# A change to a kernel

A Trainium2 kernel in raw Bass. Each change is traced through the code before it is run; then its result is given, and at the end why.

## The inputs

From the reference program:

~~~python
kernel_name = 'mk_prb_d1_jaxref_r4_a898a2'
~~~

The reference program's inputs, by name, type and shape:

~~~text
L0_attn_x: float32 [2, 1024, 1024]
L0_attn_wq: float32 [1024, 1024]
L0_attn_wk: float32 [1024, 1024]
L0_attn_wv: float32 [1024, 1024]
L0_attn_wo: float32 [1024, 1024]
L0_ffn_W_q: int32 [524288]
L0_ffn_scale: float32 [16384]
L0_ffn_zero: float32 [16384]
~~~

## The kernel

This version passes the check below. Parts that the changes do not touch are left out, as marked.

~~~python
from contextlib import ExitStack
import concourse.bass as bass
from concourse import mybir
F32 = mybir.dt.float32
F16 = mybir.dt.float16
I32 = mybir.dt.int32
ALU = mybir.AluOpType
ACT = mybir.ActivationFunctionType
AX = mybir.AxisListType
RMAX = bass.bass_isa.ReduceOp.max
P = 128
B, S, D = 2, 1024, 1024
H, HD = 32, 32
TOK = B * S
IC = D // P
TT = TOK // P
QT = S // P
PAIRS = B * H
GROUP = 64
NG = D // GROUP
VW = 2 * HD + 1
EPS = 1e-5
XN_SCALE = 2.0 ** 10
W_TOP = 2.0 ** 14
QK_SCALE = 2.0 ** -23
V_SCALE = 2.0 ** -20
MAX_SCALE = 2.0 ** -15
MASKED = 2.0 ** 60
KEY_ORDER = [0, 1, 7, 2, 6, 3, 5, 4]
BLOCKS = [(j, t) for j in KEY_ORDER for t in range(j, QT)]
SLOT = {jt: n for n, jt in enumerate(BLOCKS)}
UNIT = 4
UNITS = len(BLOCKS) // UNIT
CHUNK = 3
CHUNKS = UNITS // CHUNK
CW = CHUNK * UNIT * P
SEGMENTS = [(t, 0, 512, False) for t in range(4, QT)] + \
           [(t, 0, (t + 1) * P, True) for t in range(4)] + \
           [(t, 512, (t - 3) * P, True) for t in range(4, QT)]
NSEG = len(SEGMENTS)
SEGMENTS_AFTER_UNIT = [(0, 1), (2,), (3,), (4, 5), (6,), (7,), (8, 9), (10,), (11,)]
# ... lines 42 to 50 left out
def wait(eng, sem, value):
    if isinstance(value, int) and value <= 0:
        return
    eng.wait_ge(sem, value)
def held(eng, value):
    return value if isinstance(value, int) else eng.snap(value)
def build(nc, x, wq, wk, wv, wo, w_packed, w_scale, w_zero, cos_t, sin_t, out):
    q_scr = nc.dram_tensor("q_scr", (B, H, 2, HD, S), F16, kind="Internal").ap()
    k_scr = nc.dram_tensor("k_scr", (B, H, 2, HD, S), F16, kind="Internal").ap()
    v_scr = nc.dram_tensor("v_scr", (B, H, 2, P, 4 * VW), F16, kind="Internal").ap()
    y_scr = nc.dram_tensor("y_scr", (TT, P, D), F32, kind="Internal").ap()
    o_scr = nc.dram_tensor("o_scr", (B * IC, P, 2, S), F16, kind="Internal").ap()
    x_tiles = x.rearrange("b (t p) d -> (b t) p d", p=P)
    out_tiles = out.rearrange("b (t p) d -> (b t) p d", p=P)
    with ExitStack() as whole:
        def sb(ctx, name, shape, dt):
            return ctx.enter_context(nc.sbuf_tensor(name, shape, dt))
        def sem(name):
            return whole.enter_context(nc.semaphore(name))
        banks = [whole.enter_context(nc.psum_tensor(f"bank{i}", [P, 512], F32)) for i in range(8)]
# ... lines 71 to 73 left out
        w_up = sb(whole, "w_up", [P, 5], F32)
# ... lines 75 to 78 left out
        xnT_h = sb(whole, "xnT_h", [P, IC, TOK], F16)
        xnT_l = sb(whole, "xnT_l", [P, IC, TOK], F16)
        def pow2_scales(dve, chain, c0, c1):
            cs = slice(c0, c1)
            chain(nc.vector.tensor_scalar(w_pow2[:, cs], w_absmax[:, cs], 1e-30, None, ALU.max))
            chain(nc.vector.tensor_scalar(w_pow2[:, cs].bitcast(I32), w_pow2[:, cs].bitcast(I32),
                                          0x7F800000, None, ALU.bitwise_and))
            chain(nc.vector.reciprocal(w_up[:, cs], w_pow2[:, cs]))
            chain(nc.vector.tensor_scalar(w_up[:, cs], w_up[:, cs], W_TOP, None, ALU.mult))
            chain(nc.vector.tensor_scalar(w_down[:, cs], w_pow2[:, cs], 1.0 / W_TOP, None, ALU.mult))
        step1 = ExitStack()
        with step1:
            GT = 4
            w_raw = sb(step1, "w_raw", [P, IC, D], F32)
            wv_h = sb(step1, "wv_h", [P, IC, D], F16)
            wv_l = sb(step1, "wv_l", [P, IC, D], F16)
            xt = sb(step1, "xt", [P, 2, GT, D], F32)
            xh = sb(step1, "xh", [P, 2, D], F16)
            xl = sb(step1, "xl", [P, 2, D], F16)
            stats = sb(step1, "stats", [P, GT, 2, 6], F32)
            mv = sb(step1, "mv", [P, GT, 2], F32)
            sd = sb(step1, "sd", [P, GT], F32)
            ve = sb(step1, "ve", [P, GT], F32)
            rstd = sb(step1, "rstd", [P, GT], F32)
            tmp = sb(step1, "tmp", [P, GT], F32)
            shift = sb(step1, "shift", [P, GT], F32)
            v_st = sb(step1, "v_st", [P, 2, H, GT * VW], F16)
            wmx = sb(step1, "wmx", [P, 16], F32)
# ... lines 107 to 134 left out
            with nc.Block("norm_v") as block:
                @block.sync
                def _(sp):
                    wv_view = wv.rearrange("(c p) n -> p c n", p=P)
                    for c in range(4):
                        sp.dma_start(w_raw[:, 2 * c:2 * c + 2, :], wv_view[:, 2 * c:2 * c + 2, :]).then_inc(s_wv[c], 16)
                    for k in range(2):
                        sp.dma_start(xt[:, k], x_tiles[GT * k:GT * k + GT].rearrange("t p d -> p t d")).then_inc(s_x[k], 16)
                    wait(sp, s_wh, IC)
                    wait(sp, s_wl, IC)
                    for n in range(12):
                        if n >= 4:
                            wait(sp, s_bgm, n - 3)
                        sp.dma_start(w_raw[:, 2 * (n % 4):2 * (n % 4) + 2, :], slab_view[n]).then_inc(s_bg[n % 4], 16)
                        if n % 6 == 5:
                            k = n // 6
                            wait(sp, s_xl, GT * (k + 1))
                            sp.dma_start(xt[:, k], x_tiles[GT * (k + 2):GT * (k + 3)].rearrange("t p d -> p t d")).then_inc(s_x[k], 16)
                @block.gpsimd
                def _(pool):
                    pool.memset(ident[:], 0.0).then_inc(s_id, 1)
                    pool.wait_ge(s_id, 1)
                    pool.affine_select(out=ident[:], in_=ident[:], compare_op=ALU.not_equal, fill=1.0, base=0,
                                       pattern=[[-1, P]], channel_multiplier=1).then_inc(s_id, 1)
                    for k in range(2):
                        for h in range(GT):
                            pool.memset(v_st[:, k, :, (h + 1) * VW - 1:(h + 1) * VW], 1.0).then_inc(s_id, 1)
                    pool.wait_ge(s_wmax, 1)
                    pool.partition_all_reduce(w_absmax[:, 2:3], wmx[:, 4:5], P, RMAX).then_inc(s_wall, 1)
                    for it in range(NT1):
                        wait(pool, s_vh, 8 * (it + 1))
                        wait(pool, s_vl, 8 * (it + 1))
                        if it == 0:
                            pool.wait_ge(s_id, 2 + 2 * GT)
                        pool.dma_start(v_scr[it // 2, :, it % 2].rearrange("h p c -> p h c"), v_st[:, it % 2]).then_inc(s_vw[it % 2], 16)
                    pool.wait_ge(s_bgm, 13)
                    pool.partition_all_reduce(wmx[:, 13:16], wmx[:, 13:16], P, RMAX).then_inc(s_all4, 1)
                    for k in range(2):
                        wait(pool, s_vw[k], 32)
                @block.scalar
                def _(act):
                    act.wait_ge(s_wup, 1)
                    for c in range(IC):
                        act.activation(wv_h[:, c, :], w_raw[:, c, :], ACT.Copy, scale=w_up[:, 2:3]).then_inc(s_wh, 1)
                    def v_high(t):
                        for n in range(2):
                            wait(act, s_v, 2 * t + n + 1)
                            k, r = (t // GT) % 2, t % GT
                            if t >= 2 * GT and n == 0 and r == 0:
                                wait(act, s_vw[k], 16)
                            act.activation(v_st[:, k, 16 * n:16 * n + 16, r * VW:r * VW + HD],
                                           banks[4 + 2 * (t % 2) + n][:].rearrange("p (h d) -> p h d", d=HD),
                                           ACT.Copy, scale=V_SCALE).then_inc(s_vh, 1)
                    for it in range(NT1):
                        act.wait_ge(s_var, it + 1)
                        act.activation(sd[:], ve[:], ACT.Sqrt).then_inc(s_sd, 1)
                        act.wait_ge(s_rs, it + 1)
                        for r in range(GT):
                            t = it * GT + r
                            wait(act, s_tr, 2 * (t - 1))
                            act.activation(xh[:, t % 2], xt[:, it % 2, r], ACT.Identity, bias=shift[:, r:r + 1],
                                           scale=rstd[:, r:r + 1]).then_inc(s_xh, 1)
                            act.wait_ge(s_tr, 2 * t + 1)
                            act.activation(xnT_h[:, :, t * P:(t + 1) * P],
                                           banks[0 + 2 * (t % 2)][:].bitcast(F16).rearrange("p (c s) -> p c s", s=P),
                                           ACT.Copy).then_inc(s_th, 1)
                            if t >= 1:
                                v_high(t - 1)
                    v_high(TT - 1)
                @block.vector
                def _(dve):
                    done = [0]
                    def chain(ins):
                        done[0] += 1
                        ins.then_inc(s_chain, 1)
                        dve.wait_ge(s_chain, done[0])
                    for c in range(4):
                        dve.wait_ge(s_wv[c], 16)
                        chain(nc.vector.tensor_reduce(wmx[:, c:c + 1], w_raw[:, 2 * c:2 * c + 2, :], AX.XY, ALU.max,
                                                      apply_absolute_value=True))
                    nc.vector.tensor_reduce(wmx[:, 4:5], wmx[:, 0:4], AX.X, ALU.max).then_inc(s_wmax, 1)
                    def split_wv():
                        dve.wait_ge(s_wall, 1)
                        pow2_scales(dve, chain, 2, 3)
                        chain(nc.vector.tensor_copy(tmp[:, 0:1], w_up[:, 2:3]))
                        nc.vector.tensor_copy(tmp[:, 1:2], w_up[:, 2:3]).then_inc(s_wup, 1)
                        for c in range(IC):
                            dve.wait_ge(s_wh, c + 1)
                            nc.vector.scalar_tensor_tensor(wv_l[:, c, :], w_raw[:, c, :], w_up[:, 2:3], wv_h[:, c, :],
                                                           ALU.mult, ALU.subtract).then_inc(s_wl, 1)
                    def v_low(t):
                        for n in range(2):
                            dve.wait_ge(s_vh, 2 * t + n + 1)
                            k, r = (t // GT) % 2, t % GT
                            nc.vector.scalar_tensor_tensor(
                                v_st[:, k, 16 * n:16 * n + 16, r * VW + HD:r * VW + 2 * HD],
                                banks[4 + 2 * (t % 2) + n][:].rearrange("p (h d) -> p h d", d=HD), V_SCALE,
                                v_st[:, k, 16 * n:16 * n + 16, r * VW:r * VW + HD],
                                ALU.mult, ALU.subtract).then_inc(s_vl, 1)
                    slab = [0]
                    def slab_max():
                        n = slab[0]
                        if n < 12:
                            slab[0] += 1
                            dve.wait_ge(s_bg[n % 4], 16 * (n // 4 + 1))
                            nc.vector.tensor_reduce(wmx[:, n:n + 1], w_raw[:, 2 * (n % 4):2 * (n % 4) + 2, :], AX.XY,
                                                    ALU.max, apply_absolute_value=True).then_inc(s_bgm, 1)
                    for it in range(NT1):
                        dve.wait_ge(s_x[it % 2], 16 * (it // 2 + 1))
                        for r in range(GT):
                            for k in range(2):
                                ins = nc.vector.bn_stats(stats[:, r, k, :], xt[:, it % 2, r, 512 * k:512 * k + 512])
                        chain(ins)
                        for r in range(GT):
                            ins = nc.vector.bn_aggr(mv[:, r, :], stats[:, r, :, :].rearrange("p a b -> p (a b)"))
                        chain(ins)
                        if it == 0:
                            split_wv()
                        nc.vector.tensor_scalar(ve[:], mv[:, :, 1], EPS, None, ALU.add).then_inc(s_var, 1)
                        dve.wait_ge(s_var, it + 1)
                        dve.wait_ge(s_sd, it + 1)
                        chain(nc.vector.reciprocal(rstd[:], sd[:]))
                        chain(nc.vector.tensor_tensor(tmp[:], ve[:], rstd[:], ALU.mult))
# ... lines 258 to 261 left out
                        chain(nc.vector.tensor_tensor(tmp[:], mv[:, :, 0], rstd[:], ALU.mult))
                        nc.vector.tensor_scalar(shift[:], tmp[:], -1.0, None, ALU.mult).then_inc(s_rs, 1)
                        dve.wait_ge(s_rs, it + 1)
                        for r in range(GT):
                            t = it * GT + r
                            dve.wait_ge(s_xh, t + 1)
                            chain(nc.vector.tensor_scalar(xt[:, it % 2, r], xt[:, it % 2, r], rstd[:, r:r + 1],
                                                          shift[:, r:r + 1], ALU.mult, ALU.add))
                            wait(dve, s_tr, 2 * (t - 1))
                            nc.vector.tensor_tensor(xl[:, t % 2], xt[:, it % 2, r], xh[:, t % 2],
                                                    ALU.subtract).then_inc(s_xl, 1)
                            dve.wait_ge(s_tr, 2 * t + 2)
                            nc.vector.tensor_copy(xnT_l[:, :, t * P:(t + 1) * P],
                                                  banks[1 + 2 * (t % 2)][:].bitcast(F16).rearrange("p (c s) -> p c s", s=P)
                                                  ).then_inc(s_tl, 1)
                            if t >= 1:
                                v_low(t - 1)
                            slab_max()
                    v_low(TT - 1)
                    dve.wait_ge(s_bgm, 12)
                    for w in range(3):
# ... lines 283 to 295 left out
                def _(pe):
                    pe.wait_ge(s_id, 2)
                    def v_product(t):
                        if t == 0:
                            pe.wait_ge(s_wh, IC)
                            pe.wait_ge(s_wl, IC)
                        pe.wait_ge(s_th, t + 1)
                        pe.wait_ge(s_tl, t + 1)
                        for n in range(2):
                            wait(pe, s_vl, 2 * (t - 2) + n + 1)
                            acc = banks[4 + 2 * (t % 2) + n]
                            cols = slice(512 * n, 512 * n + 512)
                            for c in range(IC):
                                hi, lo = xnT_h[:, c, t * P:(t + 1) * P], xnT_l[:, c, t * P:(t + 1) * P]
                                pe.matmul(acc[:], hi, wv_h[:, c, cols], start=(c == 0), stop=False)
                                pe.matmul(acc[:], hi, wv_l[:, c, cols], start=False, stop=False)
                                ins = pe.matmul(acc[:], lo, wv_h[:, c, cols], start=False, stop=(c == IC - 1))
                            ins.then_inc(s_v, 1)
                    for t in range(TT):
                        for part, ready, read, bank in ((xh, s_xh, s_th, 0), (xl, s_xl, s_tl, 1)):
                            pe.wait_ge(ready, t + 1)
                            wait(pe, read, t - 1)
                            dst = banks[bank + 2 * (t % 2)][:].bitcast(F16)
                            for c in range(IC):
                                ins = pe.transpose(dst[:, c * P:(c + 1) * P], part[:, t % 2, c * P:(c + 1) * P], ident[:])
                            ins.then_inc(s_tr, 1)
                        if t >= 1:
                            v_product(t - 1)
                    v_product(TT - 1)
        step2 = ExitStack()
        with step2:
            HG = 8
            NGRP = H // HG
# ... lines 329 to 347 left out
            TC = TOK // 512
            CH = 2 * TC
            with nc.Block("qk") as block:
                @block.sync
                def _(sp):
                    sp.dma_start(cosb[:], cos_t).then_inc(s_tab, 16)
                    sp.dma_start(sinb[:], sin_t).then_inc(s_tab, 16)
                    views = [w.rearrange("(c p) n -> p c n", p=P) for w in (wq, wk)]
                    def load(g):
                        for w in range(2):
                            if not isinstance(g, int) or g > 0:
                                wait(sp, s_qwl, 2 * (g - 1) + w + 1)
                            sp.dma_start(raw[:, w], views[w][:, :, bass.ds(g * 256, 256)]).then_inc(s_raw[w], 16)
                    load(0)
                    with sp.Fori(1, NGRP) as g:
                        load(g)
                def chunk_out(eng, g, w, tc, part, ab, src):
                    scr = q_scr if w == 0 else k_scr
                    dst = scr[tc // 2, :, part, 16 * ab:16 * ab + 16, 512 * (tc % 2):512 * (tc % 2) + 512]
                    return eng.dma_start(dst[bass.ds(g * HG, HG)].rearrange("h i s -> h i s"), src)
                @block.gpsimd
                def _(pool):
                    def group(g):
                        for w in range(2):
                            for tc in range(TC):
                                m = w * TC + tc
                                k = m % 2
                                n = g * CH + m
                                wait(pool, s_pr, n + 1)
                                if m >= 2 or not isinstance(g, int):
                                    wait(pool, s_rl, 2 * (n - 1))
                                nc.gpsimd.tensor_tensor(rot[:, k, 0], prod[:, k, 0], prod[:, k, 1], ALU.subtract).then_inc(s_rot, 1)
                                nc.gpsimd.tensor_tensor(rot[:, k, 1], prod[:, k, 2], prod[:, k, 3], ALU.add).then_inc(s_rot, 1)
                    group(0)
                    with pool.Fori(1, NGRP) as g:
                        group(g)
                @block.scalar
                def _(act):
                    def group(g):
                        first = isinstance(g, int)
                        for w in range(2):
                            wait(act, s_raw[w], 16 * (g + 1))
                            if not first:
                                wait(act, s_ps, (g - 1) * CH + (w + 1) * TC)
                            for ab in range(2):
                                act.activation(wh[:, w, :, ab, :], raw[:, w].rearrange("p c (m a) -> p a c m", a=2)[:, ab],
                                               ACT.Copy, scale=w_up[:, w:w + 1]).then_inc(s_qwh, 1)
                        for w in range(2):
                            for tc in range(TC):
                                m = w * TC + tc
                                k = m % 2
                                n = g * CH + m
                                for ab in range(2):
                                    wait(act, s_rot, 2 * n + ab + 1)
                                    if ab == 0 and (m >= 2 or not first):
                                        wait(act, s_st[k], 64 * (g * (CH // 2) + m // 2))
                                    act.activation(rh[:, k, ab], rot[:, k, ab], ACT.Copy).then_inc(s_rh, 1)
                                wait(act, s_rl, 2 * (n + 1))
                                wait(act, s_rh, 2 * (n + 1))
                                for part, src in ((0, rh), (1, rl)):
                                    for ab in range(2):
                                        chunk_out(act, g, w, tc, part, ab, src[:, k, ab]).then_inc(s_st[k], 16)
                    group(0)
                    with act.Fori(1, NGRP) as g:
                        group(g)
                    for k in range(2):
                        act.wait_ge(s_st[k], 64 * NGRP * CH // 2)
                @block.vector
                def _(dve):
                    def group(g):
                        first = isinstance(g, int)
                        if first:
                            dve.wait_ge(s_tab, 32)
                        for w in range(2):
                            for ab in range(2):
                                wait(dve, s_qwh, 4 * g + 2 * w + ab + 1)
                                for c4 in range(2):
                                    cs = slice(4 * c4, 4 * c4 + 4)
                                    ins = nc.vector.scalar_tensor_tensor(
                                        wl[:, w, cs, ab, :], raw[:, w, cs].rearrange("p c (m a) -> p a c m", a=2)[:, ab],
                                        w_up[:, w:w + 1], wh[:, w, cs, ab, :], ALU.mult, ALU.subtract)
                            ins.then_inc(s_qwl, 1)
                        def rotate(m):
                            k = m % 2
                            n = g * CH + m
                            wait(dve, s_ps, n + 1)
                            if m >= 2 or not first:
                                wait(dve, s_rot, 2 * (n - 1))
                            s0 = 512 * (m % 2)
                            c, s = cosb[:, s0:s0 + 512], sinb[:, s0:s0 + 512]
                            even, odd = banks[2 * k][:], banks[2 * k + 1][:]
                            nc.vector.tensor_tensor(prod[:, k, 0], even, c, ALU.mult)
                            nc.vector.tensor_tensor(prod[:, k, 1], odd, s, ALU.mult)
                            nc.vector.tensor_tensor(prod[:, k, 2], even, s, ALU.mult)
                            nc.vector.tensor_tensor(prod[:, k, 3], odd, c, ALU.mult).then_inc(s_pr, 1)
                        def low(m):
                            k = m % 2
                            n = g * CH + m
                            for ab in range(2):
                                wait(dve, s_rh, 2 * n + ab + 1)
                                nc.vector.tensor_tensor(rl[:, k, ab], rot[:, k, ab], rh[:, k, ab],
                                                        ALU.subtract).then_inc(s_rl, 1)
                        for m in range(CH):
                            rotate(m)
                            if m >= 1:
                                low(m - 1)
                        low(CH - 1)
                    group(0)
                    with dve.Fori(1, NGRP) as g:
                        group(g)
                @block.tensor
                def _(pe):
                    def group(g):
                        first = isinstance(g, int)
                        for w in range(2):
                            wait(pe, s_qwh, 4 * g + 2 * w + 2)
                            wait(pe, s_qwl, 2 * g + w + 1)
                            for tc in range(TC):
                                m = w * TC + tc
                                k = m % 2
                                n = g * CH + m
                                if m >= 2 or not first:
                                    wait(pe, s_pr, n - 1)
                                for ab in range(2):
                                    acc = banks[2 * k + ab]
                                    for c in range(IC):
                                        hi = xnT_h[:, c, 512 * tc:512 * tc + 512]
                                        lo = xnT_l[:, c, 512 * tc:512 * tc + 512]
                                        pe.matmul(acc[:], wh[:, w, c, ab], hi, start=(c == 0), stop=False)
                                        pe.matmul(acc[:], wh[:, w, c, ab], lo, start=False, stop=False)
                                        ins = pe.matmul(acc[:], wl[:, w, c, ab], hi, start=False, stop=(c == IC - 1))
                                ins.then_inc(s_ps, 1)
                    group(0)
                    with pe.Fori(1, NGRP) as g:
                        group(g)
# ... lines 483 to 485 left out
def step3_to_5(nc, whole, sb, sem, banks, ident, xnT_h, xnT_l, w_absmax, w_up, w_down, pow2_scales,
# ... lines 487 to 491 left out
    with step3:
        OT = D // P
# ... lines 494 to 513 left out
        with nc.Block("unpack") as block:
            @block.sync
            def _(sp):
                sp.dma_start(zs[:, 0], w_zero.rearrange("(t p g) -> p t g", p=P, g=NG)).then_inc(s_zs, 16)
                sp.dma_start(zs[:, 1], w_scale.rearrange("(t p g) -> p t g", p=P, g=NG)).then_inc(s_zs, 16)
                view = w_packed.rearrange("(t p n) -> t p n", p=P, n=D // 2)
                for t in range(OT):
                    wait(sp, s_nib, t - 1)
                    sp.dma_start(packed[:, t % 2], view[t]).then_inc(s_pk[t % 2], 16)
            @block.gpsimd
            def _(pool):
                pool.wait_ge(s_fm, 1)
                pool.partition_all_reduce(w_absmax[:, 4:5], fmx[:, OT:OT + 1], P, RMAX).then_inc(s_fa, 1)
            @block.scalar
            def _(act):
                act.wait_ge(s_fu, 1)
                for t in range(OT):
                    wait(act, s_ft, 2 * (t - 1))
                    act.activation(wf_h[:, t % 2], wf[:, t], ACT.Copy, scale=w_up[:, 4:5]).then_inc(s_fh, 1)
                    act.wait_ge(s_ft, 2 * t + 1)
                    act.activation(wfT_h[:, :, t * P:(t + 1) * P],
                                   banks[2 * (t % 2)][:].bitcast(F16).rearrange("p (c s) -> p c s", s=P),
                                   ACT.Copy).then_inc(s_fth, 1)
            @block.vector
            def _(dve):
                done = [0]
                def chain(ins):
                    done[0] += 1
                    ins.then_inc(s_fc, 1)
                    dve.wait_ge(s_fc, done[0])
                dve.wait_ge(s_zs, 32)
                for t in range(OT):
                    k = t % 2
                    dve.wait_ge(s_pk[k], 16 * (t // 2 + 1))
                    nc.vector.tensor_scalar(nib[:, k, 0], packed[:, k], 15, None, ALU.bitwise_and)
                    nc.vector.tensor_scalar(nib[:, k, 1], packed[:, k], 4, None, ALU.arith_shift_right).then_inc(s_nib, 1)
                    dve.wait_ge(s_nib, t + 1)
                    zero = zs[:, 0, t, :].unsqueeze(2).to_broadcast([P, NG, GROUP // 2])
                    scale = zs[:, 1, t, :].unsqueeze(2).to_broadcast([P, NG, GROUP])
                    pairs = wf[:, t].rearrange("p (g m a) -> p a g m", g=NG, a=2)
                    for a in range(2):
                        ins = nc.vector.tensor_tensor(pairs[:, a], nib[:, k, a].rearrange("p (g m) -> p g m", g=NG), zero,
                                                      ALU.subtract)
                    chain(ins)
                    grouped = wf[:, t].rearrange("p (g m) -> p g m", g=NG)
                    chain(nc.vector.tensor_tensor(grouped, grouped, scale, ALU.mult))
                    chain(nc.vector.tensor_reduce(fmx[:, t:t + 1], wf[:, t], AX.X, ALU.max, apply_absolute_value=True))
                nc.vector.tensor_reduce(fmx[:, OT:OT + 1], fmx[:, 0:OT], AX.X, ALU.max).then_inc(s_fm, 1)
                dve.wait_ge(s_fa, 1)
                pow2_scales(dve, chain, 4, 5)
                nc.vector.tensor_scalar(ffn_scale[:], w_down[:, 4:5], 1.0 / XN_SCALE, None, ALU.mult).then_inc(s_fu, 1)
                for t in range(OT):
                    dve.wait_ge(s_fh, t + 1)
                    wait(dve, s_ft, 2 * (t - 1))
                    nc.vector.scalar_tensor_tensor(wf_l[:, t % 2], wf[:, t], w_up[:, 4:5], wf_h[:, t % 2],
                                                   ALU.mult, ALU.subtract).then_inc(s_fl, 1)
                    dve.wait_ge(s_ft, 2 * t + 2)
                    nc.vector.tensor_copy(wfT_l[:, :, t * P:(t + 1) * P],
                                          banks[1 + 2 * (t % 2)][:].bitcast(F16).rearrange("p (c s) -> p c s", s=P)
                                          ).then_inc(s_ftl, 1)
            @block.tensor
            def _(pe):
                for t in range(OT):
                    for part, ready, read, bank in ((wf_h, s_fh, s_fth, 0), (wf_l, s_fl, s_ftl, 1)):
                        pe.wait_ge(ready, t + 1)
                        wait(pe, read, t - 1)
                        dst = banks[bank + 2 * (t % 2)][:].bitcast(F16)
                        for c in range(IC):
                            ins = pe.transpose(dst[:, c * P:(c + 1) * P], part[:, t % 2, c * P:(c + 1) * P], ident[:])
                        ins.then_inc(s_ft, 1)
    step4 = ExitStack()
    with step4:
        KR = 3 * HD
# ... lines 587 to 607 left out
        POOL_W = 10 * P
# ... lines 609 to 641 left out
        GROUPS = PAIRS // 4
# ... lines 643 to 722 left out
            def _(pool):
                pool.memset(neg_id[:], 0.0).then_inc(s_const, 1)
                pool.memset(past[:], MASKED).then_inc(s_const, 1)
                pool.memset(mx[:, 1, 0:4], -3.0e38).then_inc(s_const, 1)
                pool.wait_ge(s_const, 3)
                pool.affine_select(out=neg_id[:], in_=neg_id[:], compare_op=ALU.not_equal, fill=-MASKED,
                                   base=0, pattern=[[-1, P]], channel_multiplier=1).then_inc(s_const, 1)
                for side in range(2):
                    sign = 1 - 2 * side
                    pool.affine_select(out=past[:, side], in_=past[:, side], compare_op=ALU.is_gt, fill=0.0, base=0,
                                       pattern=[[sign, P]], channel_multiplier=-sign).then_inc(s_const, 1)
                pool.wait_ge(s_const, 6)
                pool.memset(k_st[KR:KR + 2, :, :], 1.0 / MAX_SCALE).then_inc(s_const, 1)
                pool.memset(oT_s[0:1, 0, 0:1], 0.0).then_inc(s_ow, 16)
                def group_low(i):
                    wait(pool, s_oh, i)
                    nc.gpsimd.tensor_tensor(o_l[:], o32[:].rearrange("p t h d -> p (t h d)"), o_h[:],
                                            ALU.subtract).then_inc(s_ol, 1)
                def body(i, first, last):
                    for j in range(4):
                        n = 4 * i + j
                        for c in range(CHUNKS):
                            if c == 2 and j == 1 and not first:
                                group_low(i)
                            cs = slice((c + 1) * CW - POOL_W, (c + 1) * CW)
                            if c < 2:
                                wait(pool, s_hi, 2 * n + c + 1)
                            else:
                                wait(pool, s_hid, n + 1)
                            nc.gpsimd.tensor_tensor(p_l[:, j % 2, cs], p32[:, cs], p_h[:, j % 2, cs],
                                                    ALU.subtract).then_inc(s_lop, 1)
                rounds(pool, body)
                group_low(GROUPS)
# ... lines 756 to 770 left out
                def group_high(i):
                    wait(act, s_norm, 4 * i)
                    act.activation(o_h[:], o32[:].rearrange("p t h d -> p (t h d)"), ACT.Copy).then_inc(s_oh, 1)
# ... lines 774 to 837 left out
                def row_maxima(i, j):
                    n = 4 * i + j
                    wait(dve, s_max, NSEG * (n + 1))
                    nc.vector.tensor_tensor(row_max[:], mx[:, 0], mx[:, 1], ALU.max).then_inc(s_mc, 1)
# ... lines 842 to 851 left out
                def high(i, j):
                    n = 4 * i + j
                    wait(dve, s_exp, UNITS * (n + 1))
                    nc.vector.tensor_copy(p_h[:, j % 2, 2 * CW:], p32[:, 2 * CW:]).then_inc(s_hid, 1)
                def low(i, j, c):
                    n = 4 * i + j
                    cs = slice(c * CW, (c + 1) * CW - POOL_W)
                    if c < 2:
                        wait(dve, s_hi, 2 * n + c + 1)
                    else:
                        wait(dve, s_hid, n + 1)
                    nc.vector.tensor_tensor(p_l[:, j % 2, cs], p32[:, cs], p_h[:, j % 2, cs], ALU.subtract).then_inc(s_lo, 1)
                def sum_parts(i, j):
                    wait(dve, s_c, 2 * (4 * i + j) + 2)
                    nc.vector.reciprocal(rsum[:], c32[:, :, 2 * HD])
                    nc.vector.tensor_tensor(osum[:], c32[:, :, 0:HD], c32[:, :, HD:2 * HD], ALU.add).then_inc(s_nc, 1)
# ... lines 868 to 1052 left out
            def _(sp):
                view = wo.rearrange("(c p) n -> p c n", p=P)
                for c in range(4):
                    sp.dma_start(wo_raw[:, 2 * c:2 * c + 2, :], view[:, 2 * c:2 * c + 2, :]).then_inc(s_wo[c], 16)
                for c in range(4):
                    for r in range(2):
                        src = o_scr[IC * (c // 2):IC * (c // 2 + 1), :, r, 512 * (c % 2):512 * (c % 2) + 512]
                        sp.dma_start(oT[r][:, :, 512 * c:512 * c + 512], src.rearrange("c p s -> p c s")).then_inc(s_oT[c], 16)
                for k in range(2):
                    sp.dma_start(y_in[:, k], y_scr[k]).then_inc(s_y[k], 16)
                def body(i, last):
                    for k in range(2):
                        t = held(sp, 2 * i + k)
                        ahead = held(sp, t + 2)
                        wait(sp, s_add, 2 * t + 2)
                        sp.dma_start(out_tiles[bass.ds(t, 1)].rearrange("a p d -> (a p) d"), y_out[:, k]).then_inc(s_out[k], 16)
                        if not last:
                            sp.dma_start(y_in[:, k], y_scr[bass.ds(ahead, 1)].rearrange("a p d -> (a p) d")).then_inc(s_y[k], 16)
                with sp.Fori(0, TT // 2 - 1) as i:
                    body(i, False)
                body(TT // 2 - 1, True)
                for k in range(2):
                    sp.wait_ge(s_out[k], 16 * TT // 2)
            @block.scalar
            def _(act):
                for c in range(IC):
                    act.wait_ge(s_wo[c // 2], 16)
                    act.activation(wo_h[:, c, :], wo_raw[:, c, :], ACT.Copy, scale=w_up[:, 3:4]).then_inc(s_woh, 1)
            @block.vector
            def _(dve):
                for c in range(IC):
                    dve.wait_ge(s_woh, c + 1)
                    nc.vector.scalar_tensor_tensor(wo_l[:, c, :], wo_raw[:, c, :], w_up[:, 3:4], wo_h[:, c, :],
                                                   ALU.mult, ALU.subtract).then_inc(s_wol, 1)
                def body(i, first):
                    for k in range(2):
                        t = 2 * i + k
                        for n in range(2):
                            cs = slice(512 * n, 512 * n + 512)
                            wait(dve, s_op, 2 * t + n + 1)
                            if n == 0:
                                wait(dve, s_y[k], 16 * (i + 1))
                                if not first:
                                    wait(dve, s_out[k], 16 * i)
                            nc.vector.scalar_tensor_tensor(y_out[:, k, cs], banks[2 * k + n][:], attn_scale[:],
                                                           y_in[:, k, cs], ALU.mult, ALU.add).then_inc(s_add, 1)
                body(0, True)
                with dve.Fori(1, TT // 2) as i:
                    body(i, False)
            @block.tensor
            def _(pe):
                pe.wait_ge(s_woh, IC)
                pe.wait_ge(s_wol, IC)
                for c in range(4):
                    pe.wait_ge(s_oT[c], 32)
                def body(i, first):
                    for k in range(2):
                        t = 2 * i + k
                        for n in range(2):
                            if not first:
                                wait(pe, s_add, 2 * (t - 2) + n + 1)
                            acc = banks[2 * k + n]
                            cs = slice(512 * n, 512 * n + 512)
                            at = bass.ds(t * P, P)
                            for c in range(IC):
                                pe.matmul(acc[:], oT[0][:, c, at], wo_h[:, c, cs], start=(c == 0), stop=False)
                                pe.matmul(acc[:], oT[0][:, c, at], wo_l[:, c, cs], start=False, stop=False)
                                ins = pe.matmul(acc[:], oT[1][:, c, at], wo_h[:, c, cs], start=False, stop=(c == IC - 1))
                            ins.then_inc(s_op, 1)
                body(0, True)
                with pe.Fori(1, TT // 2) as i:
                    body(i, False)
_INS = ["L0_attn_x", "L0_attn_wq", "L0_attn_wk", "L0_attn_wv", "L0_attn_wo", "L0_ffn_W_q", "L0_ffn_scale", "L0_ffn_zero"]
def kernel(**inputs):
# ... lines 1127 to 1132 left out
    def give(name, a):
        a = _np.ascontiguousarray(a)
        arrays[name] = a
        args.append(nc.dram_tensor(name, a.shape, _mybir.dt.from_np(a.dtype), kind="ExternalInput").ap())
# ... lines 1137 to 1140 left out
    for name, f in (("cos_table", _np.cos), ("sin_table", _np.sin)):
        give(name, _np.tile(f(angle).T * _np.float32(QK_SCALE), (P // (HD // 2), 1)).astype(_np.float32))
    args.append(nc.dram_tensor("out_0_dram", (B, S, D), F32, kind="ExternalOutput").ap())
# ... lines 1144 to 1147 left out
~~~

## The check

Each version is built for the chip and then run in the instruction-level simulator with its race detector on. The run must end, and the outputs must be finite and agree with the reference within bounds. A version can fail by a data race, a semaphore race, a deadlock, NaN or inf, wrong values, a read of memory that it has not written, or a refusal by the build. The simulator fills memory that was never written with NaN and refuses most reads of bytes that still belong to an earlier tile.

## Change 1, to the kernel above

~~~diff
--- before.py
+++ after.py
@@ -136,10 +136,12 @@
                 @block.sync
                 def _(sp):
                     wv_view = wv.rearrange("(c p) n -> p c n", p=P)
+                    def load_x(it):
+                        sp.dma_start(xt[:, it % 2], x_tiles[GT * it:GT * it + GT].rearrange("t p d -> p t d")).then_inc(s_x[it % 2], 16)
+                    load_x(0)
                     for c in range(4):
                         sp.dma_start(w_raw[:, 2 * c:2 * c + 2, :], wv_view[:, 2 * c:2 * c + 2, :]).then_inc(s_wv[c], 16)
-                    for k in range(2):
-                        sp.dma_start(xt[:, k], x_tiles[GT * k:GT * k + GT].rearrange("t p d -> p t d")).then_inc(s_x[k], 16)
+                    load_x(1)
                     wait(sp, s_wh, IC)
                     wait(sp, s_wl, IC)
                     for n in range(12):
@@ -147,9 +149,9 @@
                             wait(sp, s_bgm, n - 3)
                         sp.dma_start(w_raw[:, 2 * (n % 4):2 * (n % 4) + 2, :], slab_view[n]).then_inc(s_bg[n % 4], 16)
                         if n % 6 == 5:
-                            k = n // 6
-                            wait(sp, s_xl, GT * (k + 1))
-                            sp.dma_start(xt[:, k], x_tiles[GT * (k + 2):GT * (k + 3)].rearrange("t p d -> p t d")).then_inc(s_x[k], 16)
+                            it = n // 6
+                            wait(sp, s_xl, GT * (it + 1))
+                            load_x(it + 2)
                 @block.gpsimd
                 def _(pool):
                     pool.memset(ident[:], 0.0).then_inc(s_id, 1)
@@ -173,9 +175,6 @@
                         wait(pool, s_vw[k], 32)
                 @block.scalar
                 def _(act):
-                    act.wait_ge(s_wup, 1)
-                    for c in range(IC):
-                        act.activation(wv_h[:, c, :], w_raw[:, c, :], ACT.Copy, scale=w_up[:, 2:3]).then_inc(s_wh, 1)
                     def v_high(t):
                         for n in range(2):
                             wait(act, s_v, 2 * t + n + 1)
@@ -185,21 +184,30 @@
                             act.activation(v_st[:, k, 16 * n:16 * n + 16, r * VW:r * VW + HD],
                                            banks[4 + 2 * (t % 2) + n][:].rearrange("p (h d) -> p h d", d=HD),
                                            ACT.Copy, scale=V_SCALE).then_inc(s_vh, 1)
-                    for it in range(NT1):
-                        act.wait_ge(s_var, it + 1)
-                        act.activation(sd[:], ve[:], ACT.Sqrt).then_inc(s_sd, 1)
-                        act.wait_ge(s_rs, it + 1)
-                        for r in range(GT):
-                            t = it * GT + r
-                            wait(act, s_tr, 2 * (t - 1))
-                            act.activation(xh[:, t % 2], xt[:, it % 2, r], ACT.Identity, bias=shift[:, r:r + 1],
-                                           scale=rstd[:, r:r + 1]).then_inc(s_xh, 1)
-                            act.wait_ge(s_tr, 2 * t + 1)
-                            act.activation(xnT_h[:, :, t * P:(t + 1) * P],
-                                           banks[0 + 2 * (t % 2)][:].bitcast(F16).rearrange("p (c s) -> p c s", s=P),
-                                           ACT.Copy).then_inc(s_th, 1)
-                            if t >= 1:
-                                v_high(t - 1)
+                    def x_high(t):
+                        it, r = t // GT, t % GT
+                        if r == 0:
+                            act.wait_ge(s_var, it + 1)
+                            act.activation(sd[:], ve[:], ACT.Sqrt).then_inc(s_sd, 1)
+                            act.wait_ge(s_rs, it + 1)
+                        wait(act, s_tr, 2 * (t - 2) + 1)
+                        wait(act, s_xl, t - 1)
+                        act.activation(xh[:, t % 2], xt[:, it % 2, r], ACT.Identity, bias=shift[:, r:r + 1],
+                                       scale=rstd[:, r:r + 1]).then_inc(s_xh, 1)
+                    x_high(0)
+                    x_high(1)
+                    act.wait_ge(s_wup, 1)
+                    for c in range(IC):
+                        act.activation(wv_h[:, c, :], w_raw[:, c, :], ACT.Copy, scale=w_up[:, 2:3]).then_inc(s_wh, 1)
+                    for t in range(TT):
+                        act.wait_ge(s_tr, 2 * t + 1)
+                        act.activation(xnT_h[:, :, t * P:(t + 1) * P],
+                                       banks[0 + 2 * (t % 2)][:].bitcast(F16).rearrange("p (c s) -> p c s", s=P),
+                                       ACT.Copy).then_inc(s_th, 1)
+                        if t + 2 < TT:
+                            x_high(t + 2)
+                        if t >= 1:
+                            v_high(t - 1)
                     v_high(TT - 1)
                 @block.vector
                 def _(dve):
@@ -208,11 +216,6 @@
                         done[0] += 1
                         ins.then_inc(s_chain, 1)
                         dve.wait_ge(s_chain, done[0])
-                    for c in range(4):
-                        dve.wait_ge(s_wv[c], 16)
-                        chain(nc.vector.tensor_reduce(wmx[:, c:c + 1], w_raw[:, 2 * c:2 * c + 2, :], AX.XY, ALU.max,
-                                                      apply_absolute_value=True))
-                    nc.vector.tensor_reduce(wmx[:, 4:5], wmx[:, 0:4], AX.X, ALU.max).then_inc(s_wmax, 1)
                     def split_wv():
                         dve.wait_ge(s_wall, 1)
                         pow2_scales(dve, chain, 2, 3)
@@ -239,7 +242,7 @@
                             dve.wait_ge(s_bg[n % 4], 16 * (n // 4 + 1))
                             nc.vector.tensor_reduce(wmx[:, n:n + 1], w_raw[:, 2 * (n % 4):2 * (n % 4) + 2, :], AX.XY,
                                                     ALU.max, apply_absolute_value=True).then_inc(s_bgm, 1)
-                    for it in range(NT1):
+                    def statistics(it):
                         dve.wait_ge(s_x[it % 2], 16 * (it // 2 + 1))
                         for r in range(GT):
                             for k in range(2):
@@ -248,8 +251,6 @@
                         for r in range(GT):
                             ins = nc.vector.bn_aggr(mv[:, r, :], stats[:, r, :, :].rearrange("p a b -> p (a b)"))
                         chain(ins)
-                        if it == 0:
-                            split_wv()
                         nc.vector.tensor_scalar(ve[:], mv[:, :, 1], EPS, None, ALU.add).then_inc(s_var, 1)
                         dve.wait_ge(s_var, it + 1)
                         dve.wait_ge(s_sd, it + 1)
@@ -262,21 +263,35 @@
                         chain(nc.vector.tensor_tensor(tmp[:], mv[:, :, 0], rstd[:], ALU.mult))
                         nc.vector.tensor_scalar(shift[:], tmp[:], -1.0, None, ALU.mult).then_inc(s_rs, 1)
                         dve.wait_ge(s_rs, it + 1)
-                        for r in range(GT):
-                            t = it * GT + r
-                            dve.wait_ge(s_xh, t + 1)
-                            chain(nc.vector.tensor_scalar(xt[:, it % 2, r], xt[:, it % 2, r], rstd[:, r:r + 1],
-                                                          shift[:, r:r + 1], ALU.mult, ALU.add))
-                            wait(dve, s_tr, 2 * (t - 1))
-                            nc.vector.tensor_tensor(xl[:, t % 2], xt[:, it % 2, r], xh[:, t % 2],
-                                                    ALU.subtract).then_inc(s_xl, 1)
-                            dve.wait_ge(s_tr, 2 * t + 2)
-                            nc.vector.tensor_copy(xnT_l[:, :, t * P:(t + 1) * P],
-                                                  banks[1 + 2 * (t % 2)][:].bitcast(F16).rearrange("p (c s) -> p c s", s=P)
-                                                  ).then_inc(s_tl, 1)
-                            if t >= 1:
-                                v_low(t - 1)
-                            slab_max()
+                    def x_low(t):
+                        it, r = t // GT, t % GT
+                        dve.wait_ge(s_xh, t + 1)
+                        chain(nc.vector.tensor_scalar(xt[:, it % 2, r], xt[:, it % 2, r], rstd[:, r:r + 1],
+                                                      shift[:, r:r + 1], ALU.mult, ALU.add))
+                        wait(dve, s_tr, 2 * (t - 1))
+                        nc.vector.tensor_tensor(xl[:, t % 2], xt[:, it % 2, r], xh[:, t % 2],
+                                                ALU.subtract).then_inc(s_xl, 1)
+                    statistics(0)
+                    x_low(0)
+                    x_low(1)
+                    for c in range(4):
+                        dve.wait_ge(s_wv[c], 16)
+                        chain(nc.vector.tensor_reduce(wmx[:, c:c + 1], w_raw[:, 2 * c:2 * c + 2, :], AX.XY, ALU.max,
+                                                      apply_absolute_value=True))
+                    nc.vector.tensor_reduce(wmx[:, 4:5], wmx[:, 0:4], AX.X, ALU.max).then_inc(s_wmax, 1)
+                    split_wv()
+                    for t in range(TT):
+                        dve.wait_ge(s_tr, 2 * t + 2)
+                        nc.vector.tensor_copy(xnT_l[:, :, t * P:(t + 1) * P],
+                                              banks[1 + 2 * (t % 2)][:].bitcast(F16).rearrange("p (c s) -> p c s", s=P)
+                                              ).then_inc(s_tl, 1)
+                        if t + 2 < TT:
+                            if (t + 2) % GT == 0:
+                                statistics((t + 2) // GT)
+                            x_low(t + 2)
+                        if t >= 1:
+                            v_low(t - 1)
+                        slab_max()
                     v_low(TT - 1)
                     dve.wait_ge(s_bgm, 12)
                     for w in range(3):
@@ -296,9 +311,6 @@
                 def _(pe):
                     pe.wait_ge(s_id, 2)
                     def v_product(t):
-                        if t == 0:
-                            pe.wait_ge(s_wh, IC)
-                            pe.wait_ge(s_wl, IC)
                         pe.wait_ge(s_th, t + 1)
                         pe.wait_ge(s_tl, t + 1)
                         for n in range(2):
@@ -306,6 +318,9 @@
                             acc = banks[4 + 2 * (t % 2) + n]
                             cols = slice(512 * n, 512 * n + 512)
                             for c in range(IC):
+                                if t == 0 and n == 0:
+                                    pe.wait_ge(s_wh, c + 1)
+                                    pe.wait_ge(s_wl, c + 1)
                                 hi, lo = xnT_h[:, c, t * P:(t + 1) * P], xnT_l[:, c, t * P:(t + 1) * P]
                                 pe.matmul(acc[:], hi, wv_h[:, c, cols], start=(c == 0), stop=False)
                                 pe.matmul(acc[:], hi, wv_l[:, c, cols], start=False, stop=False)
@@ -383,16 +398,19 @@
                         group(g)
                 @block.scalar
                 def _(act):
-                    def group(g):
-                        first = isinstance(g, int)
+                    def split(g, w):
+                        wait(act, s_raw[w], 16 * (g + 1))
+                        wait(act, s_ps, (g - 1) * CH + (w + 1) * TC)
+                        for ab in range(2):
+                            act.activation(wh[:, w, :, ab, :], raw[:, w].rearrange("p c (m a) -> p a c m", a=2)[:, ab],
+                                           ACT.Copy, scale=w_up[:, w:w + 1]).then_inc(s_qwh, 1)
+                    def group(g, last=False):
+                        first = isinstance(g, int) and g == 0
                         for w in range(2):
-                            wait(act, s_raw[w], 16 * (g + 1))
-                            if not first:
-                                wait(act, s_ps, (g - 1) * CH + (w + 1) * TC)
-                            for ab in range(2):
-                                act.activation(wh[:, w, :, ab, :], raw[:, w].rearrange("p c (m a) -> p a c m", a=2)[:, ab],
-                                               ACT.Copy, scale=w_up[:, w:w + 1]).then_inc(s_qwh, 1)
-                        for w in range(2):
+                            if w == 0:
+                                split(g, 1)
+                            elif not last:
+                                split(g + 1, 0)
                             for tc in range(TC):
                                 m = w * TC + tc
                                 k = m % 2
@@ -407,26 +425,28 @@
                                 for part, src in ((0, rh), (1, rl)):
                                     for ab in range(2):
                                         chunk_out(act, g, w, tc, part, ab, src[:, k, ab]).then_inc(s_st[k], 16)
+                    split(0, 0)
                     group(0)
-                    with act.Fori(1, NGRP) as g:
+                    with act.Fori(1, NGRP - 1) as g:
                         group(g)
+                    group(NGRP - 1, last=True)
                     for k in range(2):
                         act.wait_ge(s_st[k], 64 * NGRP * CH // 2)
                 @block.vector
                 def _(dve):
-                    def group(g):
-                        first = isinstance(g, int)
+                    def split(g, w):
+                        for ab in range(2):
+                            wait(dve, s_qwh, 4 * g + 2 * w + ab + 1)
+                            for c4 in range(2):
+                                cs = slice(4 * c4, 4 * c4 + 4)
+                                ins = nc.vector.scalar_tensor_tensor(
+                                    wl[:, w, cs, ab, :], raw[:, w, cs].rearrange("p c (m a) -> p a c m", a=2)[:, ab],
+                                    w_up[:, w:w + 1], wh[:, w, cs, ab, :], ALU.mult, ALU.subtract)
+                        ins.then_inc(s_qwl, 1)
+                    def group(g, last=False):
+                        first = isinstance(g, int) and g == 0
                         if first:
                             dve.wait_ge(s_tab, 32)
-                        for w in range(2):
-                            for ab in range(2):
-                                wait(dve, s_qwh, 4 * g + 2 * w + ab + 1)
-                                for c4 in range(2):
-                                    cs = slice(4 * c4, 4 * c4 + 4)
-                                    ins = nc.vector.scalar_tensor_tensor(
-                                        wl[:, w, cs, ab, :], raw[:, w, cs].rearrange("p c (m a) -> p a c m", a=2)[:, ab],
-                                        w_up[:, w:w + 1], wh[:, w, cs, ab, :], ALU.mult, ALU.subtract)
-                            ins.then_inc(s_qwl, 1)
                         def rotate(m):
                             k = m % 2
                             n = g * CH + m
@@ -448,13 +468,19 @@
                                 nc.vector.tensor_tensor(rl[:, k, ab], rot[:, k, ab], rh[:, k, ab],
                                                         ALU.subtract).then_inc(s_rl, 1)
                         for m in range(CH):
+                            if m == 0:
+                                split(g, 1)
+                            if m == TC and not last:
+                                split(g + 1, 0)
                             rotate(m)
                             if m >= 1:
                                 low(m - 1)
                         low(CH - 1)
+                    split(0, 0)
                     group(0)
-                    with dve.Fori(1, NGRP) as g:
+                    with dve.Fori(1, NGRP - 1) as g:
                         group(g)
+                    group(NGRP - 1, last=True)
                 @block.tensor
                 def _(pe):
                     def group(g):
~~~

### Trace

1. The hunks in order.
   - sync: `load_x(0)` is issued before the `w_raw` loads and `load_x(1)` after them (xt, s_x). The later reload is renamed.
   - scalar: `x_high(t)` runs two tiles ahead, and the wv_h split comes after `x_high(1)` (xh, sd, wv_h, s_xh, s_wh).
   - vector: `statistics`, `x_low` two ahead; the wmx maxima and `split_wv` move behind `x_low(1)` (wmx, tmp, xl, s_xl, s_wl).
   - tensor: the s_wh/s_wl waits go per chunk c.
   - qk scalar: `split(g, w)`; `split(g, 1)` opens the group, `split(g + 1, 0)` sits before the w = 1 half; the last group is peeled (wh, s_qwh).
   - qk vector: the same split at `m == 0` and `m == TC` (wl, s_qwl).

2. sync. Can the reload overwrite xt[:, 0] early? `wait(sp, s_xl, GT * (it + 1))` needs 4 for it = 0. The fourth s_xl comes from `x_low(3)`, whose subtract follows `dve.wait_ge(s_xh, t + 1)` with 4. Both readers of all four rows have then finished. For it = 1 the value is 8, from `x_low(7)`. s_bgm 8 at n = 11 comes from slab 7 at t = 7, and `statistics(3)` is reached at t = 10, so the load is issued in time. w_raw is overwritten only behind `wait(sp, s_wl, IC)`.

3. scalar in norm_v. xh[:, t % 2] is rewritten at t. Its former readers are the transpose of xh(t-2), which makes s_tr 2(t-2)+1, and the vector subtract for t-2, which makes s_xl t-1. Both are waited for. At t = 2 the values are 1 and 1; at t = 15 they are 27 and 14. For sd: at t = 4 the Sqrt waits s_var 2, which DVE increments only after the chained reciprocal of group 0. That closes.

4. vector in norm_v. `statistics(1)` runs at loop t = 2 and overwrites rstd and shift. ACT's last reader of the old values is `x_high(3)`. DVE waited s_xh 4 in `x_low(3)` at t = 1, so the read is over. tmp[:, 1:2] from `split_wv` is complete before the s_wh waits pass, because ACT waits s_wup first. wmx[:, 0:5] is rewritten by slab_max after s_wall, which follows s_wmax.

5. Is there a cycle in norm_v? First trips: ACT `x_high(0)` needs s_var 1, and DVE gives it in `statistics(0)`. `x_low(1)` waits s_tr 0, which is skipped. The maxima lead to Pool, s_wall, s_wup, then ACT's wv_h and DVE's wv_l. PE transposes tiles 0 and 1 without needing either copy, since `wait(pe, read, t - 1)` is at most 0. At t = 2 ACT does th(2), then the Sqrt for `x_high(4)`; before that it needed s_v 2 for `v_high(0)`, which needs only th 1, tl 1 and the weights. DVE at t = 2 waits s_tr 6, and PE reaches it after `v_product(0)`. `v_low(1)` needs `v_high(1)`, behind `x_high(4)`, which needs `statistics(1)`, done earlier in the same DVE trip. At the end, t = 14 and 15 skip the run-ahead. No cycle shows.

6. tensor. At t = 0, n = 0 chunk c waits s_wh c+1 and s_wl c+1, and n = 1 follows in the same stream after all eight. Those waits cover both column halves, as each chunk is written whole.

7. qk buffers and counts. TC = 2048 / 512 = 4, CH = 8. HG = 8 and H = 32 give NGRP = 4. s_qwh order on ACT stays (0,0), (0,1), (1,0), (1,1), so 4g + 2w + ab + 1 keeps its meaning; s_qwl likewise. `split(g + 1, 0)` waits s_ps g·8 + 4, when PE has read wh[:, 0] four times in group g; that is the right release. For g = 0, w = 0 and 1 give -4 and 0, which are skipped. The peeled group has g = 3 and `first` false, so its waits stay.

8. qk order across ACT and DVE. Does the split in mid-group fall at the same place on both engines? ACT's order in group 0: `split(0, 1)`, chunks m = 0..3, then `split(1, 0)`, then m = 4. Each chunk includes the unchanged `wait(act, s_rl, 2 * (n + 1))` before its stores. DVE's order: `split(0, 1)`, rotate(0), rotate(1), low(0), rotate(2), low(1), rotate(3), low(2); then at m = 4 `split(1, 0)`, rotate(4), low(3). The low half lags the rotation by one chunk.

9. Values by hand. After low(2), s_rl = 6. ACT at m = 3 has n = 3: it gets s_rot 7 and 8 (from rotate(3) through Pool), writes rh, raises s_rh to 8, then waits s_rl 8. The two missing increments come only from low(3), which DVE issues after `split(1, 0)` and rotate(4). DVE's `split(1, 0)` first does `wait(dve, s_qwh, 4 * g + 2 * w + ab + 1)` with g = 1, w = 0, ab = 0, so 5. ACT has raised s_qwh to 4 by then, with two from `split(0, 0)` and two from `split(0, 1)`. The fifth comes from ACT's `split(1, 0)`, which stands in its stream after chunk m = 3.

10. Can anything break this? Another writer of s_rl: only `low` on DVE in the printed lines. Another writer of s_qwh: only ACT's `split`. Each engine meets its waits in its own stream order; the waiting instruction precedes the one the other side needs. ACT holds at s_rl 8, and DVE holds at s_qwh 5. In the old order all splits of a group came ahead of its chunks on both engines, so no split stood between rotate(3) and low(3). The finding is a two-engine cycle, independent of timing.

11. The rest. PE waits at group 1 on s_qwh 6, and SP stalls once its s_qwl waits exceed 2. The loops after group 0 are never entered by ACT or DVE. Lines left out between the blocks do not touch this cycle.

12. Forecast: norm_v holds up, with the reuse of xh closed by `wait(act, s_xl, t - 1)`. In qk, the first group stops on every schedule, ACT at s_rl ≥ 8 and DVE at s_qwh ≥ 5. No possible race found ranks above it. The run should end as a deadlock.

Verdict before the run: it deadlocks (chance of passing: 3 in 100).

### Result

The version deadlocked.

~~~text
DeadlockException: Deadlock detected!
simulate(): machine quiescent with 44 timeline(s) still parked — deadlock:
  core 0 I-1925: parked on SemWait { wait: SyncWait { sync_type: semaphore, id: 139, ant_name: Some("rotation_products_ready"), wait_mode: sem_ge_imm, wait_value: Some(5), wait_reg: None }, receive_overhead_ns: 8 }
  core 0 I-2060: parked on SemWait { wait: SyncWait { sync_type: semaphore, id: 142, ant_name: Some("rotated_low_ready"), wait_mode: sem_ge_imm, wait_value: Some(8), wait_reg: None }, receive_overhead_ns: 4 }
  core 0 I-2522: parked on SemWait { wait: SyncWait { sync_type: semaphore, id: 136, ant_name: Some("qk_weight_high"), wait_mode: sem_ge_imm, wait_value: Some(5), wait_reg: None }, receive_overhead_ns: 7 }
  core 0 I-3139: parked on SemWait { wait: SyncWait { sync_type: semaphore, id: 139, ant_name: Some("rotation_products_ready"), wait_mode: sem_ge_imm, wait_value: Some(5), wait_reg: None }, receive_overhead_ns: 29 }
[cut]
~~~

## Trying a fix

Step 9 found it: `rotated_low_ready` 8 is ACT's s_rl wait in chunk 3, `qk_weight_high` 5 DVE's wait in `split(1, 0)`. The `rotation_products_ready` 5 waits follow from the missing rotate(4). The message is cut. DVE must issue `low(TC - 1)` before `split(g + 1, 0)`.

~~~diff
--- before.py
+++ after.py
@@ -471,9 +471,9 @@
                             if m == 0:
                                 split(g, 1)
-                            if m == TC and not last:
-                                split(g + 1, 0)
                             rotate(m)
                             if m >= 1:
                                 low(m - 1)
+                            if m == TC and not last:
+                                split(g + 1, 0)
                         low(CH - 1)
                     split(0, 0)
~~~

low(3) raises s_rl to 8 before DVE waits for s_qwh 5, so ACT leaves chunk 3 and reaches its own split. rotate(4) needs only s_ps 5 and s_rot 6, and PE has both weight halves of group 0 for it. Counts and orders of s_qwh and s_qwl stay, and s_ps still guards wh and wl. The other split, at `m == 0`, follows low(CH - 1). What remains is a race hidden behind the deadlock, or trouble in the peeled loops; neither shows. Chance of passing: 92 in 100.

The patched version passed the check.

The pass confirms the cycle and its cure: `low(3)` is now issued before `split(g + 1, 0)`, and the run-ahead in both blocks stays. Given up is only DVE's placing of that split ahead of `rotate(4)` and `low(3)`. In the forecast, "The other split, at `m == 0`, follows low(CH - 1)" holds for later groups; in group 0 it follows `split(0, 0)`. The patched version was not run on a chip.

## Why change 1 failed

The rule comes from the code: each stream stops at its own wait, so an increment that another engine needs has to be issued ahead of a wait for that engine's later work. The first kernel had the same s_rl wait, but both engines did all of a group's splits ahead of its chunks. A chip would hang too; the Trainium skill's page on debugging hangs lists unsatisfiable semaphore waits as a cause.

The trace in hindsight. The forecast was right, by the true cause. Steps 8 and 9 decided it.

Step 11 is false in "PE waits at group 1 on s_qwh 6". PE never leaves group 0: `wait(pe, s_pr, n - 1)` at m = 6 needs 5, and rotate(0) to rotate(3) give 4. This is only a side effect of the cycle.

The patched version keeps the norm_v rewrite, so the simulator's check settles the doubts closed in steps 2 to 6 for the simulator alone.

To carry over. When work is moved into the middle of a loop on two engines that signal each other, compare the order at the new place: if one engine runs a stage behind, check that the lagging increments which the other engine waits for ahead of its moved work are issued before the first engine waits for that work.
